# Full-width products in the triangular inverse, widened norm sums and grid rounding of the decayed keys and queries in the delta-attention pipeline

A Trainium2 kernel in raw Bass, reviewed for correctness before it was run.

## The reference

~~~python
import numpy as np
import jax
import jax.numpy as jnp
def _softmax(x, axis=-1):
    return jax.nn.softmax(x, axis=axis)
def _gelu(x):
    return jax.nn.gelu(x, approximate=True)
def _silu(x):
    return jax.nn.silu(x)
def _sigmoid(x):
    return jax.nn.sigmoid(x)
def _layernorm(x, axis=-1, eps=1e-05):
    m = jnp.mean(x, axis=axis, keepdims=True)
    v = jnp.var(x, axis=axis, keepdims=True)
    return (x - m) / jnp.sqrt(v + eps)
def _scatter_add(tgt, idx, src, axis=0):
    return tgt.at[idx].add(src)
def _segment_sum(src, seg, n):
    return jax.ops.segment_sum(src, seg, n)
kernel_name = 'mk_seq_postln_d1_jaxref_r8_1e1d17'
def setup_inputs(seed: int=0):
    np.random.seed(seed)
    _w = jnp.asarray
    def _L0_attn_setup():
        import jax, jax.numpy as jnp
        import numpy as np
        B, S, D = (2, 256, 256)
        H, HD = (32, 128)
        P = H * HD
        K = 4
        F_ = 1024
        EPS = 1e-06
        def _rmsnorm(x, w, eps=EPS):
            xf = x.astype(jnp.float32)
            y = xf * jax.lax.rsqrt(jnp.mean(xf * xf, axis=-1, keepdims=True) + eps)
            return (y * w).astype(x.dtype)
        def _short_conv(x, w):
            k = w.shape[1]
            xp = jnp.pad(x, ((0, 0), (k - 1, 0), (0, 0)))
            y = sum((xp[:, j:j + x.shape[1], :] * w[:, j] for j in range(k)))
            return jax.nn.silu(y)
        def _l2norm(x, eps=1e-06):
            return x * jax.lax.rsqrt(jnp.sum(x * x, axis=-1, keepdims=True) + eps)
        def _kda(q, k, v, g, beta):
            scale = q.shape[-1] ** (-0.5)
            q = _l2norm(q) * scale
            k = _l2norm(k)
            tm = lambda a: jnp.swapaxes(a, 0, 1)
            qs, ks_, vs, gs, bs = (tm(q), tm(k), tm(v), tm(g), tm(beta))
            bsz, h, hd = (q.shape[0], q.shape[2], q.shape[3])
            S0 = jnp.zeros((bsz, h, hd, hd), jnp.float32)
            def step(St, inp):
                qt, kt, vt, gt, bt = inp
                St = St * jnp.exp(gt)[..., None]
                err = jnp.einsum('bhk,bhkv->bhv', kt, St)
                St = St + bt[..., None, None] * kt[..., None] * (vt - err)[..., None, :]
                ot = jnp.einsum('bhk,bhkv->bhv', qt, St)
                return (St, ot)
            _, o = jax.lax.scan(step, S0, (qs, ks_, vs, gs, bs))
            return jnp.swapaxes(o, 0, 1)
        key = jax.random.key(seed)
        ks = jax.random.split(key, 20)
        std = 0.02
        inp = {'x': jax.random.normal(ks[0], (B, S, D), jnp.float32), 'norm1_w': jnp.ones((D,), jnp.float32), 'wq': jax.random.normal(ks[1], (D, P), jnp.float32) * std, 'wk': jax.random.normal(ks[2], (D, P), jnp.float32) * std, 'wv': jax.random.normal(ks[3], (D, P), jnp.float32) * std, 'conv_q': jax.random.normal(ks[4], (P, K), jnp.float32) * 0.5, 'conv_k': jax.random.normal(ks[5], (P, K), jnp.float32) * 0.5, 'conv_v': jax.random.normal(ks[6], (P, K), jnp.float32) * 0.5, 'f_a': jax.random.normal(ks[7], (D, HD), jnp.float32) * std, 'f_b': jax.random.normal(ks[8], (HD, P), jnp.float32) * std, 'A_log': jnp.log(jax.random.uniform(ks[9], (H,), jnp.float32, 1.0, 16.0)), 'dt_bias': jnp.zeros((P,), jnp.float32), 'b_w': jax.random.normal(ks[10], (D, H), jnp.float32) * std, 'g_a': jax.random.normal(ks[11], (D, HD), jnp.float32) * std, 'g_b': jax.random.normal(ks[12], (HD, P), jnp.float32) * std, 'onorm_w': jnp.ones((HD,), jnp.float32), 'wo': jax.random.normal(ks[13], (P, D), jnp.float32) * std, 'norm2_w': jnp.ones((D,), jnp.float32), 'w1': jax.random.normal(ks[14], (D, F_), jnp.float32) * std, 'w2': jax.random.normal(ks[15], (F_, D), jnp.float32) * std, 'w3': jax.random.normal(ks[16], (D, F_), jnp.float32) * std}
        return inp
    _L0_attn_in = _L0_attn_setup()
    def _L0_ffn_setup():
        import jax, jax.numpy as jnp
        import numpy as np
        HIDDEN = 256
        INTER = 704
        B, S = (2, 256)
        def _ternary(key, shape):
            return jax.random.randint(key, shape, -1, 2).astype(jnp.float32)
        key = jax.random.key(seed)
        ks = jax.random.split(key, 7)
        x = jax.random.normal(ks[0], (B, S, HIDDEN), dtype=jnp.float32)
        gate_w = _ternary(ks[1], (INTER, HIDDEN))
        up_w = _ternary(ks[2], (INTER, HIDDEN))
        down_w = _ternary(ks[3], (HIDDEN, INTER))
        gate_s = jax.random.uniform(ks[4], (INTER,), minval=0.01, maxval=0.1, dtype=jnp.float32)
        up_s = jax.random.uniform(ks[5], (INTER,), minval=0.01, maxval=0.1, dtype=jnp.float32)
        down_s = jax.random.uniform(ks[6], (HIDDEN,), minval=0.01, maxval=0.1, dtype=jnp.float32)
        return {'x': x, 'gate_w': gate_w, 'up_w': up_w, 'down_w': down_w, 'gate_s': gate_s, 'up_s': up_s, 'down_s': down_s}
    _L0_ffn_in = _L0_ffn_setup()
    _d = {'L0_attn_x': _L0_attn_in['x'], 'L0_attn_norm1_w': _L0_attn_in['norm1_w'], 'L0_attn_wq': _L0_attn_in['wq'], 'L0_attn_wk': _L0_attn_in['wk'], 'L0_attn_wv': _L0_attn_in['wv'], 'L0_attn_conv_q': _L0_attn_in['conv_q'], 'L0_attn_conv_k': _L0_attn_in['conv_k'], 'L0_attn_conv_v': _L0_attn_in['conv_v'], 'L0_attn_f_a': _L0_attn_in['f_a'], 'L0_attn_f_b': _L0_attn_in['f_b'], 'L0_attn_A_log': _L0_attn_in['A_log'], 'L0_attn_dt_bias': _L0_attn_in['dt_bias'], 'L0_attn_b_w': _L0_attn_in['b_w'], 'L0_attn_g_a': _L0_attn_in['g_a'], 'L0_attn_g_b': _L0_attn_in['g_b'], 'L0_attn_onorm_w': _L0_attn_in['onorm_w'], 'L0_attn_wo': _L0_attn_in['wo'], 'L0_attn_norm2_w': _L0_attn_in['norm2_w'], 'L0_attn_w1': _L0_attn_in['w1'], 'L0_attn_w2': _L0_attn_in['w2'], 'L0_attn_w3': _L0_attn_in['w3'], 'L0_ffn_gate_w': _L0_ffn_in['gate_w'], 'L0_ffn_up_w': _L0_ffn_in['up_w'], 'L0_ffn_down_w': _L0_ffn_in['down_w'], 'L0_ffn_gate_s': _L0_ffn_in['gate_s'], 'L0_ffn_up_s': _L0_ffn_in['up_s'], 'L0_ffn_down_s': _L0_ffn_in['down_s']}
    _x0 = _d['L0_attn_x']
    _d['L0_attn_x'] = jax.random.normal(jax.random.fold_in(jax.random.key(seed), 1), (8, 256, 256), dtype=_x0.dtype)
    del _x0
    return _d
def reference(L0_attn_x, L0_attn_norm1_w, L0_attn_wq, L0_attn_wk, L0_attn_wv, L0_attn_conv_q, L0_attn_conv_k, L0_attn_conv_v, L0_attn_f_a, L0_attn_f_b, L0_attn_A_log, L0_attn_dt_bias, L0_attn_b_w, L0_attn_g_a, L0_attn_g_b, L0_attn_onorm_w, L0_attn_wo, L0_attn_norm2_w, L0_attn_w1, L0_attn_w2, L0_attn_w3, L0_ffn_gate_w, L0_ffn_up_w, L0_ffn_down_w, L0_ffn_gate_s, L0_ffn_up_s, L0_ffn_down_s):
    def _L0_attn_ref(x, norm1_w, wq, wk, wv, conv_q, conv_k, conv_v, f_a, f_b, A_log, dt_bias, b_w, g_a, g_b, onorm_w, wo, norm2_w, w1, w2, w3):
        import jax, jax.numpy as jnp
        import numpy as np
        B, S, D = (2, 256, 256)
        H, HD = (32, 128)
        P = H * HD
        K = 4
        F_ = 1024
        EPS = 1e-06
        def _rmsnorm(x, w, eps=EPS):
            xf = x.astype(jnp.float32)
            y = xf * jax.lax.rsqrt(jnp.mean(xf * xf, axis=-1, keepdims=True) + eps)
            return (y * w).astype(x.dtype)
        def _short_conv(x, w):
            k = w.shape[1]
            xp = jnp.pad(x, ((0, 0), (k - 1, 0), (0, 0)))
            y = sum((xp[:, j:j + x.shape[1], :] * w[:, j] for j in range(k)))
            return jax.nn.silu(y)
        def _l2norm(x, eps=1e-06):
            return x * jax.lax.rsqrt(jnp.sum(x * x, axis=-1, keepdims=True) + eps)
        def _kda(q, k, v, g, beta):
            scale = q.shape[-1] ** (-0.5)
            q = _l2norm(q) * scale
            k = _l2norm(k)
            tm = lambda a: jnp.swapaxes(a, 0, 1)
            qs, ks_, vs, gs, bs = (tm(q), tm(k), tm(v), tm(g), tm(beta))
            bsz, h, hd = (q.shape[0], q.shape[2], q.shape[3])
            S0 = jnp.zeros((bsz, h, hd, hd), jnp.float32)
            def step(St, inp):
                qt, kt, vt, gt, bt = inp
                St = St * jnp.exp(gt)[..., None]
                err = jnp.einsum('bhk,bhkv->bhv', kt, St)
                St = St + bt[..., None, None] * kt[..., None] * (vt - err)[..., None, :]
                ot = jnp.einsum('bhk,bhkv->bhv', qt, St)
                return (St, ot)
            _, o = jax.lax.scan(step, S0, (qs, ks_, vs, gs, bs))
            return jnp.swapaxes(o, 0, 1)
        bsz, seq, _ = x.shape
        h = _rmsnorm(x, norm1_w)
        q = _short_conv(h @ wq, conv_q).reshape(bsz, seq, H, HD)
        k = _short_conv(h @ wk, conv_k).reshape(bsz, seq, H, HD)
        v = _short_conv(h @ wv, conv_v).reshape(bsz, seq, H, HD)
        g = (h @ f_a @ f_b).reshape(bsz, seq, H, HD).astype(jnp.float32)
        g = g + dt_bias.reshape(H, HD)
        g = -jnp.exp(A_log)[:, None] * jax.nn.softplus(g)
        beta = jax.nn.sigmoid((h @ b_w).astype(jnp.float32))
        o = _kda(q.astype(jnp.float32), k.astype(jnp.float32), v.astype(jnp.float32), g, beta)
        gate = (h @ g_a @ g_b).reshape(bsz, seq, H, HD)
        og = o * jax.nn.sigmoid(gate.astype(jnp.float32))
        og = og * jax.lax.rsqrt(jnp.mean(og * og, axis=-1, keepdims=True) + EPS)
        o = (og * onorm_w).astype(x.dtype).reshape(bsz, seq, P)
        x = x + o @ wo
        h2 = _rmsnorm(x, norm2_w)
        ffn = jax.nn.silu(h2 @ w1) * (h2 @ w3) @ w2
        return x + ffn
    def _L0_ffn_ref(x, gate_w, up_w, down_w, gate_s, up_s, down_s):
        import jax, jax.numpy as jnp
        import numpy as np
        HIDDEN = 256
        INTER = 704
        B, S = (2, 256)
        def _ternary(key, shape):
            return jax.random.randint(key, shape, -1, 2).astype(jnp.float32)
        b, s, h = x.shape
        xf = x.reshape(b * s, h)
        g = jnp.einsum('th,ih->ti', xf, gate_w) * gate_s
        u = jnp.einsum('th,ih->ti', xf, up_w) * up_s
        hdn = jax.nn.silu(g) * u
        out = jnp.einsum('ti,hi->th', hdn, down_w) * down_s
        return out.reshape(b, s, -1)
    x = L0_attn_x
    x = _layernorm(x + _L0_attn_ref(x, L0_attn_norm1_w, L0_attn_wq, L0_attn_wk, L0_attn_wv, L0_attn_conv_q, L0_attn_conv_k, L0_attn_conv_v, L0_attn_f_a, L0_attn_f_b, L0_attn_A_log, L0_attn_dt_bias, L0_attn_b_w, L0_attn_g_a, L0_attn_g_b, L0_attn_onorm_w, L0_attn_wo, L0_attn_norm2_w, L0_attn_w1, L0_attn_w2, L0_attn_w3), axis=-1)
    x = _layernorm(x + _L0_ffn_ref(x, L0_ffn_gate_w, L0_ffn_up_w, L0_ffn_down_w, L0_ffn_gate_s, L0_ffn_up_s, L0_ffn_down_s), axis=-1)
    return x
_drawn_inputs = setup_inputs
def setup_inputs(seed=0):
    import zlib
    import numpy as np
    out = dict(_drawn_inputs(seed))
    spreads = {'L0_attn_norm1_w': (1.0, 0.2),
     'L0_attn_dt_bias': (0.0, 0.8),
     'L0_attn_onorm_w': (1.0, 0.2),
     'L0_attn_norm2_w': (1.0, 0.6)}
    factors = {'L0_attn_f_a': 8.0,
     'L0_attn_f_b': 8.0,
     'L0_attn_g_a': 6.688,
     'L0_attn_g_b': 6.688,
     'L0_attn_w1': 2.713,
     'L0_attn_w2': 2.685,
     'L0_attn_w3': 2.69}
    for name, (base, spread) in spreads.items():
        noise = np.random.default_rng([zlib.crc32(name.encode()), seed]).standard_normal(out[name].shape)
        drawn = base * np.exp(spread * noise) if base else spread * noise
        out[name] = jnp.asarray(drawn.astype(out[name].dtype))
    for name, factor in factors.items():
        out[name] = (out[name] * factor).astype(out[name].dtype)
    return out
~~~

## The kernel before

This version passed the check below.

Parts that the change does not touch are left out, as marked.

~~~python
from contextlib import ExitStack
import concourse.bass as bass
from concourse import mybir
F32 = mybir.dt.float32
I32 = mybir.dt.int32
ALU = mybir.AluOpType
ACT = mybir.ActivationFunctionType
P = 128
B, S, D = 8, 256, 256
H, HD, TAPS = 32, 128, 4
FF, INTER = 1024, 704
TOK = B * S
TILES = TOK // P
KD = D // P
PAIRS = B // 2
COLS = 2 * S
CH = COLS // P
STEPS = H * PAIRS
LEVELS = 7
HALF = P // 2
EPS = 1e-6
LN_EPS = 1e-5
FK = FF // P
IK = -(-INTER // P)
BIG = 1e17
def need(eng, sem, value):
    if not isinstance(value, int) or value > 0:
        eng.wait_ge(sem, value)
def capped(steps):
    return min(steps, STEPS) if isinstance(steps, int) else steps
def halves(ap, m, second):
    return ap.rearrange("p (r two m) -> p r two m", two=2, m=m)[:, :, second, :]
def delta_kernel(nc, ins, out):
    with ExitStack() as top:
        def sb(name, shape, dt=F32, ctx=top):
            return ctx.enter_context(nc.sbuf_tensor(name, shape, dt))
        def sem(name):
            return top.enter_context(nc.semaphore(name))
        bank = [top.enter_context(nc.psum_tensor(f"bank{i}", [P, 512], F32)) for i in range(8)]
        y_sb = sb("y_sb", [P, TILES, D])
        ident = sb("ident", [P, P])
        n2w = sb("n2w", [P, KD])
        powers = sb("powers", [P, 2, TILES])
        onorm = sb("onorm", [P, 1])
        with ExitStack() as att:
            with nc.allow_non_contiguous_dma(reason="small vectors, once"):
                attention(nc, ins, att, bank, y_sb, ident, n2w, powers, onorm)
        with ExitStack() as ffn:
            with nc.allow_non_contiguous_dma(reason="small vectors, once"):
                feed_forward(nc, ins, out, ffn, bank, y_sb, ident, n2w, powers)
def attention(nc, ins, ctx, bank, y_sb, ident, n2w, powers, onorm):
    def sb(name, shape, dt=F32):
        return ctx.enter_context(nc.sbuf_tensor(name, shape, dt))
    def sem(name):
        return ctx.enter_context(nc.semaphore(name))
    hT = sb("hT", [P, KD, TOK])
    faT = sb("faT", [P, TOK])
    gaT = sb("gaT", [P, TOK])
    masks = sb("masks", [P, LEVELS, HALF], I32)
    ones = sb("ones", [P, 1])
    conv_all = sb("conv_all", [P, 3, H, TAPS])
    dt_all = sb("dt_all", [P, H])
    negA_all = sb("negA_all", [P, H])
    beta_all = sb("beta_all", [P, TILES, H])
    L = sb("L", [P, LEVELS, CH * P])
    Pm = sb("Pm", [P, LEVELS, CH * P])
    with ExitStack() as pro:
        def psb(name, shape, dt=F32):
            return pro.enter_context(nc.sbuf_tensor(name, shape, dt))
        def psem(name):
            return pro.enter_context(nc.semaphore(name))
        h_tok = psb("h_tok", [P, TILES, D])
        sq = psb("sq", [P, D])
        ssq = psb("ssq", [P, TILES])
        ms = psb("ms", [P, TILES])
        rs = psb("rs", [P, TILES])
        n1w = psb("n1w", [P, KD])
        fa = psb("fa", [P, KD, HD])
        ga = psb("ga", [P, KD, HD])
        bw = psb("bw", [P, KD, H])
        beta_th = psb("beta_th", [P, CH, H])
# ... lines 82 to 97 left out
        with nc.Block() as block:
            @block.sync
            def _(sp):
# ... lines 101 to 112 left out
                sp.dma_start(dt_all[:, :], ins["L0_attn_dt_bias"].rearrange("(h p) -> p h", p=P)).then_inc(w_in, 16)
                sp.dma_start(negA_all[:, :], ins["L0_attn_A_log"].rearrange("(o h) -> o h", o=1).to_broadcast([P, H])
                             ).then_inc(w_in, 16)
                sp.wait_ge(w_in, 16 * 13)
            @block.gpsimd
            def _(pool):
                pool.memset(powers[:, 0, :], 0.5).then_inc(const_set, 1)
                pool.memset(powers[:, 1, :], -0.5).then_inc(const_set, 1)
                pool.memset(ones[:, :], 1.0).then_inc(const_set, 1)
                pool.memset(L[:, :, :], 0.0).then_inc(cleared, 1)
                pool.wait_ge(const_set, 2)
# ... lines 124 to 126 left out
            def _(act):
# ... lines 128 to 133 left out
                for g in range(PAIRS):
                    for k in range(KD):
                        act.wait_ge(hT_mm, KD * g + k + 1)
                        act.activation(hT[:, k, g * COLS:(g + 1) * COLS], bank[k][:, :], ACT.Copy,
                                       scale=n1w[:, k:k + 1]).then_inc(hT_done, 1)
                    act.wait_ge(beta_mm, g + 1)
                    act.wait_ge(beta_done, g) if g else None
                    act.activation(beta_th[:, :, :], bank[4][:, 0:CH * H].rearrange("p (n h) -> p n h", n=CH), ACT.Tanh,
                                   scale=0.5).then_inc(beta_tanh, 1)
            @block.vector
            def _(dve):
                dve.memset(Pm[:, :, :], 0.0)
                dve.wait_ge(squares_done, TILES)
                dve.tensor_scalar(ms[:, :], ssq[:, :], 1.0 / D, EPS, ALU.mult, ALU.add).then_inc(ms_done, 1)
                dve.wait_ge(negA_exp, 1)
                dve.tensor_scalar(negA_all[:, :], negA_all[:, :], -1.0, None, ALU.mult)
                dve.wait_ge(rs_done, 1)
                for i in range(TILES):
                    dve.tensor_scalar(h_tok[:, i, :], y_sb[:, i, :], rs[:, i:i + 1], None, ALU.mult).then_inc(h_done, 1)
                for g in range(PAIRS):
                    for i, dst in enumerate((faT, gaT)):
# ... lines 155 to 157 left out
                    dve.tensor_scalar(beta_all[:, CH * g:CH * (g + 1), :], beta_th[:, :, :], 0.5, 0.5, ALU.mult,
                                      ALU.add).then_inc(beta_done, 1)
            @block.tensor
            def _(pe):
# ... lines 162 to 209 left out
    X = sb("X", [P, 2, 2, CH * P])
    BT = sb("BT", [P, 2, CH * P])
# ... lines 212 to 224 left out
    PJ, AB, PB, XB, MB = bank[0:2], bank[2:4], bank[4], bank[5], bank[6:8]
# ... lines 226 to 247 left out
    o_turned, oT_ready, y_mm, y_added = sem("o_turned"), sem("oT_ready"), sem("y_mm"), sem("y_added")
    def chunk(n):
        return slice(n * P, (n + 1) * P)
    def ab_view(l):
# ... lines 252 to 257 left out
    with nc.Block() as block:
        @block.sync
        def _(sp):
            def load_fb(h):
                sp.dma_start(f_b[:, :], ins["L0_attn_f_b"][:, bass.ts(h, HD)]).then_inc(fb_in, 16)
            def load_qkv(h):
                for i, name in enumerate("kqv"):
                    sp.dma_start(w_qkv[:, i, :, :],
                                 ins[f"L0_attn_w{name}"].rearrange("(k p) c -> p k c", p=P)[:, :, bass.ts(h, HD)]
                                 ).then_inc(qkv_in, 16)
            def load_gb(h):
                sp.dma_start(g_b[:, :], ins["L0_attn_g_b"][:, bass.ts(h, HD)]).then_inc(gb_in, 16)
            def load_wo(h):
                sp.dma_start(w_o[:, :], ins["L0_attn_wo"][bass.ts(h, HD), :]).then_inc(wo_in, 16)
            load_fb(0)
            load_qkv(0)
# ... lines 274 to 284 left out
            sp.wait_ge(qkv_in, 48 * H)
        @block.tensor
        def _(pe):
            def decay_projection(g, k, t):
# ... lines 289 to 292 left out
                elif k == 1:
                    need(pe, conv_ready[2], t + 2)
                else:
                    pe.wait_ge(g_x, PAIRS * g + k - 1)
                pe.matmul(PJ[b][:, :], f_b[:, :], faT[:, k * COLS:(k + 1) * COLS], start=True, stop=True
                          ).then_inc(g_mm, 1)
            def project(i, t, j, g):
                s, pair = t + 1, (j + 1) % 4
                if i == 0:
                    if j == 3:
                        pe.wait_ge(qkv_in, 48 * (g + 1))
                        pe.wait_ge(g_x, PAIRS * (g + 1))
                    need(pe, conv_ready[2], s)
                elif i == 1:
                    if j == 3:
                        pe.wait_ge(g_x, PAIRS * (g + 1) - 1)
                    need(pe, gate_ready, t)
                else:
                    pe.wait_ge(conv_ready[0], s + 1)
                for k in range(KD):
                    mm = pe.matmul(PJ[i % 2][:, :], w_qkv[:, i, k, :], hT[:, k, pair * COLS:(pair + 1) * COLS],
                                   start=(k == 0), stop=(k == KD - 1))
                mm.then_inc(proj_mm[i], 1)
            def sums(t):
                s = t + 1
                pe.wait_ge(squares_ready, s + 1)
                pe.wait_ge(qk_ready, s + 1)
                need(pe, y_added, 2 * (t - 1))
                for a in range(3):
                    for n in range(CH):
                        mm = pe.matmul(MB[1][:, CH * a + n:CH * a + n + 1], prods[:, a, chunk(n)], ones[:, :],
                                       start=True, stop=True)
                mm.then_inc(sums_mm, 1)
            def turn_v(t):
                pe.wait_ge(silu_ready[2], t + 2)
                pe.wait_ge(sums_ready, t + 2)
                for n in range(CH):
                    mm = pe.transpose(MB[1][:, chunk(n)], v_silu[:, chunk(n)], ident[:, :])
                mm.then_inc(v_turned, 1)
            def pairs_level(l, t, q):
                m = 1 << l
                if l == 0:
                    pe.wait_ge(kq_init, t + 1)
                    need(pe, b_ready, 7 * t - 1)
                else:
                    pe.wait_ge(kq_up, 7 * t + l)
                    pe.wait_ge(ks_up, 7 * t + l)
                    need(pe, b_ready, 7 * t + l - 1)
                for n in range(CH):
                    rhs = kq[:, q, :, chunk(n)].rearrange("p k (r two m) -> p k r two m", two=2, m=m)[:, :, :, 1, :]
                    mm = pe.matmul(ab_view(l)[:, :, n, :], ksuf[:, q, chunk(n)], rhs, start=True, stop=True)
                mm.then_inc(ab_mm, 1)
            def inverse_p(l, t, q):
                m = 1 << l
                pe.wait_ge(l_ready, 7 * t + l + 1)
                if l == 0:
                    pe.wait_ge(x_init, t + 1)
                else:
                    pe.wait_ge(x_up, 7 * t + l)
                need(pe, p_ready, 7 * t + l)
                for n in range(CH):
                    mm = pe.matmul(PB[:, n * HALF:(n + 1) * HALF], L[:, l, chunk(n)],
                                   halves(X[:, q, 0, chunk(n)], m, 0), start=True, stop=True)
                mm.then_inc(p_mm, 1)
            def inverse_x(l, t, q):
                m = 1 << l
                pe.wait_ge(p_ready, 7 * t + l + 1)
                need(pe, x_up, 7 * t + l)
                for n in range(CH):
                    if l < LEVELS - 1:
                        pe.matmul(XB[:, n * HALF:(n + 1) * HALF], X[:, q, 1, chunk(n)],
                                  halves(Pm[:, l, chunk(n)], m, 0), start=True, stop=True)
                    mm = pe.matmul(XB[:, (CH + n) * HALF:(CH + n + 1) * HALF], Pm[:, l, chunk(n)],
                                   halves(X[:, q, 1, chunk(n)], m, 1), start=True, stop=True)
                mm.then_inc(x_mm, 1)
            def gate(t, j, hd):
                pair = (j - 1) % 4
                if j == 1:
                    pe.wait_ge(gb_in, 16 * (hd + 1))
                if j == 3:
                    need(pe, g_x, capped(PAIRS * (hd + 2) - 1))
                pe.wait_ge(conv_ready[1], capped(t + 1))
                for n in range(CH):
                    c = pair * COLS + n * P
                    mm = pe.matmul(PJ[1][:, chunk(n)], gaT[:, c:c + P], g_b[:, :], start=True, stop=True)
                mm.then_inc(gate_mm, 1)
            def turn_k(t, q):
                pe.wait_ge(ks_up, 7 * t)
                pe.wait_ge(r_ready, capped(t + 1))
                for b in range(2):
                    mm = pe.transpose(MB[1][:, chunk(b)], ksuf[:, q, chunk(2 * b)], ident[:, :])
                mm.then_inc(k_turned, 1)
            def first_u(t, q):
                pe.wait_ge(x_up, 7 * t)
                pe.wait_ge(r_ready, t)
                need(pe, z_ready, t - 1)
                for b in range(2):
                    mm = pe.matmul(MB[0][:, chunk(b)], X[:, q, 1, chunk(2 * b)], r_tok[:, q, 2 * b, :],
                                   start=True, stop=True)
                mm.then_inc(u0_mm, 1)
            def first_state(t):
                pe.wait_ge(k_ready, t)
                pe.wait_ge(u0_ready, t)
                for b in range(2):
                    mm = pe.matmul(MB[0][:, chunk(b)], k_tok[:, b, :], u_tok[:, 2 * b, :], start=True, stop=True)
                mm.then_inc(s1_mm, 1)
            def state_k(t, q):
                pe.wait_ge(s1_ready, t)
                pe.wait_ge(kq_up, 7 * t)
                for b in range(2):
                    mm = pe.matmul(MB[0][:, chunk(b)], kq[:, q, 0, chunk(2 * b + 1)], state[:, b, :],
                                   start=True, stop=True)
                mm.then_inc(ks0_mm, 1)
            def second_u(t, q):
                pe.wait_ge(r1_ready, t)
                for b in range(2):
                    mm = pe.matmul(MB[0][:, chunk(b)], X[:, q, 1, chunk(2 * b + 1)], r1[:, b, :], start=True, stop=True)
                mm.then_inc(u1_mm, 1)
            def outputs(t, q):
                pe.wait_ge(u1_ready, t)
                pe.wait_ge(b_ready, 7 * t)
                for n in range(CH):
                    mm = pe.matmul(MB[0][:, chunk(n)], BT[:, q, chunk(n)], u_tok[:, n, :], start=True, stop=(n % 2 == 0))
                    if n % 2:
                        mm = pe.matmul(MB[0][:, chunk(n)], kq[:, q, 1, chunk(n)], state[:, n // 2, :],
                                       start=False, stop=True)
                mm.then_inc(o_mm, 1)
            def turn_o(t):
                pe.wait_ge(o_ready, t - 1)
                pe.wait_ge(k_ready, capped(t))
                for n in range(CH):
                    mm = pe.transpose(MB[1][:, chunk(n)], o_tok[:, n, :], ident[:, :])
                mm.then_inc(o_turned, 1)
            def output_product(t, j, hd, i):
# ... lines 427 to 513 left out
        def _(act):
# ... lines 515 to 523 left out
            def decay_of_step(t, j, g):
                pair, o = (j + 1) % 4, (j + 1) % 2
                if j == 3:
                    act.wait_ge(soft_ready, g + 1)
                    act.wait_ge(head_ready, g + 1)
                need(act, kq_init, t)
                need(act, kq_up, 7 * (t - 1) + 1)
                need(act, ks_up, 7 * (t - 1) + 1)
                act.activation(decay[:, o, :], soft[:, pair * COLS:(pair + 1) * COLS], ACT.Exp,
                               scale=negA_h[:, :]).then_inc(decay_ready, 1)
            def last_tap(i, t, j, g):
                act.wait_ge(proj_mm[i], t + 2)
                need(act, silu_ready[i], t + 1)
                if i == 0 and j == 3:
                    act.wait_ge(head_ready, g + 1)
                act.activation(conv[:, i, :], PJ[i % 2][:, :], ACT.Copy, scale=conv_h[:, i, TAPS - 1:TAPS]
                               ).then_inc(tap3[i], 1)
            def tanh(i, t):
                act.wait_ge(conv_ready[i], t + 2)
                act.activation(th[:, i, :], conv[:, i, :], ACT.Tanh, scale=0.5).then_inc(tanh_ready[i], 1)
            def squares(t):
                act.wait_ge(silu_ready[0], t + 2)
                act.wait_ge(silu_ready[1], t + 2)
                need(act, sums_mm, t + 1)
                act.activation(prods[:, 0, :], ksuf[:, squares.o, :], ACT.Square)
                act.activation(prods[:, 1, :], q_silu[:, :], ACT.Square).then_inc(squares_ready, 1)
            def minus_p(l, t):
                act.wait_ge(p_mm, 7 * t + l + 1)
                act.activation(halves(Pm[:, l, :], 1 << l, 0),
                               PB[:, 0:CH * HALF].rearrange("p (r m) -> p r m", m=1 << l), ACT.Copy, scale=-1.0
                               ).then_inc(p_ready, 1)
            def slot(t, j, hd, front=False, middle=False, back=False, outp=False, ahead=False):
                o = (j + 1) % 2
                g = hd + 1
                if front:
                    decay_of_step(t, j, g)
                if back:
                    minus_p(6, t - 1)
                    act.wait_ge(gate_mm, t)
                    need(act, z_ready, t - 1)
                    act.activation(gate_th[:, :, :], PJ[1][:, :].rearrange("p (n v) -> p n v", n=CH), ACT.Tanh,
                                   scale=0.5).then_inc(gate_ready, 1)
                    act.wait_ge(k_turned, t)
                    need(act, s1_mm, t - 1)
                    act.activation(k_tok[:, :, :], MB[1][:, 0:2 * P].rearrange("p (b d) -> p b d", b=2), ACT.Copy
                                   ).then_inc(k_ready, 1)
                if front:
                    last_tap(0, t, j, g)
                if middle:
                    minus_p(0, t)
                if back:
                    act.wait_ge(u0_mm, t)
                    need(act, o_mm, t - 1)
                    act.activation(u_tok[:, 0:CH:2, :], MB[0][:, 0:2 * P].rearrange("p (b d) -> p b d", b=2), ACT.Copy
                                   ).then_inc(u0_ready, 1)
                if front:
# ... lines 580 to 583 left out
                if outp:
                    act.wait_ge(o_turned, t - 1)
                    act.activation(o_T[:, :], MB[1][:, :], ACT.Copy, scale=onorm[:, :]).then_inc(oT_ready, 1)
                if back:
                    act.wait_ge(s1_mm, t)
                    act.activation(state[:, :, :], MB[0][:, 0:2 * P].rearrange("p (b d) -> p b d", b=2), ACT.Copy
                                   ).then_inc(s1_ready, 1)
                if front:
# ... lines 592 to 604 left out
                if back:
                    act.wait_ge(u1_mm, t)
                    act.activation(u_tok[:, 1:CH:2, :], MB[0][:, 0:2 * P].rearrange("p (b d) -> p b d", b=2), ACT.Copy
                                   ).then_inc(u1_ready, 1)
                if middle:
# ... lines 610 to 630 left out
        def _(dve):
            def decay_bias(g):
                dve.tensor_copy(dt_h[:, :], dt_all[:, bass.ds(g, 1)])
                dve.drain()
            def decay_x(g, k):
                b = (k + 1) % 2
                dve.wait_ge(g_mm, PAIRS * g + k + 1)
                need(dve, decay_ready, PAIRS * (g - 1) + k + 1)
                dve.tensor_scalar(soft[:, k * COLS:(k + 1) * COLS], PJ[b][:, :], dt_h[:, :], None, ALU.add
                                  ).then_inc(g_x, 1)
            def decay_exp1(g):
                dve.wait_ge(g_exp, PAIRS * (g + 1))
                dve.tensor_scalar(expx[:, :], expx[:, :], BIG, 1.0, ALU.min, ALU.add).then_inc(exp1_ready, 1)
            def decay_soft(g):
                dve.wait_ge(ln_ready, g + 1)
                need(dve, decay_ready, PAIRS * g)
                dve.tensor_tensor(soft[:, :], soft[:, :], expx[:, :], ALU.max).then_inc(soft_ready, 1)
            def head_scalars(g):
                need(dve, decay_ready, PAIRS * g)
                need(dve, tap3[2], PAIRS * g)
                dve.tensor_copy(negA_h[:, :], negA_all[:, bass.ds(g, 1)])
                dve.tensor_copy(beta_h[:, :].unsqueeze(2), beta_all[:, :, bass.ds(g, 1)])
                dve.tensor_copy(conv_h[:, :, :].unsqueeze(2), conv_all[:, :, bass.ds(g, 1), :]).then_inc(head_ready, 1)
                dve.drain()
            def taps(i, t):
                dve.wait_ge(tap3[i], t + 2)
                acc = conv[:, i, :].rearrange("p (b s) -> p b s", b=2)
                src = PJ[i % 2][:, :].rearrange("p (b s) -> p b s", b=2)
                for back in range(1, TAPS):
                    w = conv_h[:, i, TAPS - 1 - back:TAPS - back]
                    op = dve.scalar_tensor_tensor(out=acc[:, :, back:], in0=src[:, :, :S - back], scalar=w,
                                                  in1=acc[:, :, back:], op0=ALU.mult, op1=ALU.add)
                    if back < TAPS - 1:
                        dve.drain()
                op.then_inc(conv_ready[i], 1)
            def silu(i, t, dst):
                dve.wait_ge(tanh_ready[i], t + 2)
                if i == 0:
                    need(dve, k_turned, t)
                if i == 1:
                    need(dve, squares_ready, t + 1)
                    need(dve, qk_ready, t + 1)
                if i == 2:
                    need(dve, v_turned, t + 1)
                dve.scalar_tensor_tensor(out=dst, in0=th[:, i, :], scalar=1.0, in1=conv[:, i, :], op0=ALU.add,
                                         op1=ALU.mult).then_inc(silu_ready[i], 1)
            def norms(t, j):
                pair = (j + 1) % 4
                dve.wait_ge(sums_mm, t + 2)
                need(dve, rho_ready, t + 1)
                need(dve, bt_init, t + 1)
                need(dve, x_init, t + 1)
                dve.tensor_scalar(sk4[:, :], MB[1][:, 0:CH], 4 * EPS, 0.25, ALU.add, ALU.mult)
                dve.tensor_scalar(rk[:, :], MB[1][:, 0:CH], 4 * EPS, None, ALU.add)
                dve.tensor_scalar(sq_eps[:, pair, :], MB[1][:, CH:2 * CH], 4 * EPS, 4 * HD * EPS, ALU.add, ALU.mult)
                dve.tensor_copy(qk_diag[:, :], MB[1][:, 2 * CH:3 * CH])
                dve.drain()
                dve.reciprocal(rk[:, :], rk[:, :])
                dve.drain()
                dve.tensor_tensor(gamma[:, :], rk[:, :], beta_h[:, CH * pair:CH * (pair + 1)], ALU.mult
                                  ).then_inc(sums_ready, 1)
            def scaled_v(t, o):
                dve.wait_ge(v_turned, t + 2)
                dve.wait_ge(rho_ready, t + 2)
                need(dve, u0_mm, t)
                dve.tensor_tensor(r_tok[:, o, :, :], MB[1][:, :].rearrange("p (n v) -> p n v", n=CH),
                                  rho[:, :].unsqueeze(2).to_broadcast([P, CH, HD]), ALU.mult).then_inc(r_ready, 1)
            def first_kq(t, o):
                dve.wait_ge(decay_ready, t + 2)
                need(dve, o_mm, t)
                dve.tensor_tensor(kq[:, o, 0, :], ksuf[:, o, :], decay[:, o, :], ALU.mult)
                dve.tensor_tensor(kq[:, o, 1, :], q_silu[:, :], decay[:, o, :], ALU.mult).then_inc(kq_init, 1)
            def level(l, t, q):
                m = 1 << l
                dve.wait_ge(ab_mm, 7 * t + l + 1)
                if l:
                    dve.wait_ge(total_up, 6 * t + l)
                    dve.wait_ge(b_ready, 7 * t + l)
                else:
                    dve.wait_ge(bt_init, t + 1)
                need(dve, p_mm, 7 * (t - 1) + l + 1)
                step = 2 if l == LEVELS - 1 else 1
                view = kq[:, q, :, :].rearrange("p k (r two m) -> p k r two m", two=2, m=m)[:, :, step - 1::step, 1, :]
                tot = total(q, l).rearrange("p (r two) -> p r two", two=2)[:, step - 1::step, 0]
                r = tot.shape[1]
                dve.tensor_tensor(view, view, tot.unsqueeze(1).unsqueeze(3).to_broadcast([P, 2, r, m]), ALU.mult
                                  ).then_inc(kq_up, 1)
                mask = masks[:, l, :].rearrange("p (r m) -> p r m", m=m).unsqueeze(1).to_broadcast([P, CH, HALF // m, m])
                for i, dst, done in ((0, L[:, l, :], l_ready), (1, BT[:, q, :], b_ready)):
                    out = dst.rearrange("p (n r two m) -> p n r two m", n=CH, two=2, m=m)[:, :, :, 1, :]
                    src = ab_view(l)[:, i, :, :].rearrange("p n (r m) -> p n r m", m=m)
                    dve.copy_predicated(out, mask, src).then_inc(done, 1)
            def x_update(l, t, q):
                m = 1 << l
                dve.wait_ge(x_mm, 7 * t + l + 1)
                if l == 0:
                    dve.wait_ge(x_init, t + 1)
                if l < LEVELS - 1:
                    x = X[:, q, :, :]
                    both = bass.AP(x.tensor, x.offset, [list(x.ap[0]), [CH * P + m, 2], [2 * m, CH * P // (2 * m)], [1, m]])
                    src = XB[:, :].rearrange("p (w r m) -> p w r m", w=2, m=m)
                else:
                    both = halves(X[:, q, 1, :], m, 1)
                    src = XB[:, CH * HALF:].rearrange("p (r m) -> p r m", m=m)
                dve.tensor_tensor(both, src, both, ALU.add).then_inc(x_up, 1)
            def y_add(t, j, i):
                tile = CH * ((j - 2) % 4) + 2 * i
                dve.wait_ge(y_mm, 2 * (t - 2) + i + 1)
                y = y_sb[:, tile:tile + 2, :]
                dve.tensor_tensor(y, MB[1][:, :].rearrange("p (n d) -> p n d", n=2), y, ALU.add).then_inc(y_added, 1)
            def slot(t, j, hd, front=False, middle=False, back=False, outp=False, ahead=False):
                q, o = j % 2, (j + 1) % 2
                g = hd + 1
                if front and j == 3:
                    head_scalars(g)
                if ahead:
                    decay_bias(g)
                if middle:
                    level(0, t, q)
                if outp:
                    dve.wait_ge(ssq_ready, t - 1)
                    dve.scalar_tensor_tensor(out=f_arg[:, :], in0=z_ssq[:, :], scalar=1.0 / HD,
                                             in1=sq_eps[:, (j - 2) % 4, :], op0=ALU.mult, op1=ALU.add
                                             ).then_inc(f_arg_ready, 1)
                if back:
# ... lines 756 to 762 left out
                if outp:
                    dve.wait_ge(f_ready, t - 1)
                    dve.tensor_tensor(o_tok[:, :, :], z_tok[:, :, :],
                                      f_norm[:, :].unsqueeze(2).to_broadcast([P, CH, HD]), ALU.mult).then_inc(o_ready, 1)
                if middle:
                    level(2, t, q)
# ... lines 769 to 774 left out
                if front:
                    silu(1, t, q_silu[:, :])
                    taps(2, t)
                if outp:
# ... lines 779 to 785 left out
                if back:
                    dve.wait_ge(ks0_mm, t)
                    dve.tensor_tensor(r1[:, :, :], r_tok[:, o, 1:CH:2, :],
                                      MB[0][:, 0:2 * P].rearrange("p (b d) -> p b d", b=2), ALU.subtract
                                      ).then_inc(r1_ready, 1)
                if ahead:
# ... lines 792 to 807 left out
                if back:
# ... lines 809 to 811 left out
                    dve.scalar_tensor_tensor(out=z_tok[:, :, :], in0=gate_th[:, :, :], scalar=1.0,
                                             in1=MB[0][:, :].rearrange("p (n v) -> p n v", n=CH), op0=ALU.add,
                                             op1=ALU.mult).then_inc(z_ready, 1)
                if front:
# ... lines 816 to 825 left out
            decay_exp1(0)
            decay_soft(0)
            run_slots(dve, slot)
        @block.gpsimd
        def _(pool):
            def level(l, t, q):
                m = 1 << l
                pool.wait_ge(ab_mm, 7 * t + l + 1)
                if l == 0:
                    pool.wait_ge(kq_init, t + 1)
                tot = total(q, l).rearrange("p (r two) -> p r two", two=2)
                if l < LEVELS - 1:
                    if l:
                        pool.wait_ge(total_up, 6 * t + l)
                    pool.tensor_tensor(total(q, l + 1), tot[:, :, 0], tot[:, :, 1], ALU.mult).then_inc(total_up, 1)
                step = 2 if l == LEVELS - 1 else 1
                view = ksuf[:, q, :].rearrange("p (r two m) -> p r two m", two=2, m=m)[:, 0::step, 0, :]
                tot = tot[:, 0::step, 1]
                pool.tensor_tensor(view, view, tot.unsqueeze(2).to_broadcast([P, tot.shape[1], m]), ALU.mult
                                   ).then_inc(ks_up, 1)
            def wide(cols):
                return cols[:, :].unsqueeze(2).to_broadcast([P, CH, P])
            def slot(t, j, hd, front=False, middle=False, back=False, outp=False, ahead=False):
                q, o = j % 2, (j + 1) % 2
                eye = ident[:, :].unsqueeze(1).to_broadcast([P, CH, P])
                if outp:
                    pool.wait_ge(f_arg_ready, t - 1)
                    pool.tensor_tensor(f_norm[:, :], f_arg[:, :], powers[:, 1, 0:CH], ALU.pow).then_inc(f_ready, 1)
                if middle:
                    for l in range(4):
                        level(l, t, q)
                if front:
                    pool.wait_ge(silu_ready[0], t + 2)
                    pool.wait_ge(silu_ready[1], t + 2)
                    need(pool, sums_mm, t + 1)
                    pool.tensor_tensor(prods[:, 2, :], ksuf[:, o, :], q_silu[:, :], ALU.mult).then_inc(qk_ready, 1)
                if middle:
                    level(4, t, q)
                    level(5, t, q)
                if front:
                    pool.wait_ge(sums_ready, t + 2)
                    need(pool, r_ready, t + 1)
                    pool.tensor_tensor(rho[:, :], sk4[:, :], powers[:, 0, 0:CH], ALU.pow).then_inc(rho_ready, 1)
                if middle:
                    level(6, t, q)
                if front:
# ... lines 872 to 876 left out
                    need(pool, o_mm, t)
                    pool.tensor_tensor(BT[:, o, :].rearrange("p (n i) -> p n i", n=CH), eye, wide(qk_diag), ALU.mult
                                       ).then_inc(bt_init, 1)
            run_slots(pool, slot)
def run_slots(eng, slot):
    full = dict(front=True, middle=True, back=True, outp=True)
    slot(-1, 3, -1, front=True)
    slot(0, 0, 0, front=True, middle=True)
    slot(1, 1, 0, front=True, middle=True, back=True)
    with eng.Fori(0, H - 1) as h:
        for i in range(PAIRS):
            slot(PAIRS * h + 2 + i, (2 + i) % PAIRS, h + (2 + i) // PAIRS, ahead=(i == 0), **full)
    slot(STEPS - 2, 2, H - 1, **full)
    slot(STEPS - 1, 3, H - 1, middle=True, back=True, outp=True)
    slot(STEPS, 0, H, back=True, outp=True)
    slot(STEPS + 1, 1, H, outp=True)
def feed_forward(nc, ins, out, ctx, bank, y_sb, ident, n2w, powers):
    def sb(name, shape, dt=F32):
        return ctx.enter_context(nc.sbuf_tensor(name, shape, dt))
    def sem(name):
        return ctx.enter_context(nc.semaphore(name))
    LASTI = INTER - (IK - 1) * P
# ... lines 899 to 932 left out
    UNITS = FK + IK
# ... lines 934 to 937 left out
    with nc.Block() as block:
        @block.sync
        def _(sp):
# ... lines 941 to 954 left out
            with sp.Fori(1, PAIRS) as g:
                sp.wait_ge(res_done, 4 * g - 2)
                sp.dma_start(xin[:, :, :], xr[:, bass.ts(g, CH), :]).then_inc(x_in, 16)
                sp.wait_ge(ln_done, 2 * g)
                sp.dma_start(outr[:, bass.ts(g - 1, CH), :], fin[:, :, :]).then_inc(out_done, 16)
            sp.wait_ge(ln_done, 2 * PAIRS)
            sp.dma_start(outr[:, TILES - CH:TILES, :], fin[:, :, :]).then_inc(out_done, 16)
# ... lines 962 to 1020 left out
        def _(act):
            for n in range(3 * IK):
# ... lines 1023 to 1028 left out
                else:
                    act.activation(down_T[0:rows(c), c, :], bank[n % 8][0:rows(c), 0:D], ACT.Copy).then_inc(w_copied, 1)
            def group(g):
                need(act, ms_done, g)
# ... lines 1033 to 1072 left out
        def _(dve):
# ... lines 1074 to 1083 left out
            def layernorm(dst, count, out_wait):
# ... lines 1085 to 1089 left out
                dve.drain()
                dve.tensor_scalar(var[:, :].unsqueeze(2), mv[:, :, 1:2], LN_EPS, None, ALU.add).then_inc(var_done, 1)
                dve.wait_ge(rstd_done, count)
                need(dve, out_done, out_wait)
# ... lines 1094 to 1098 left out
            def group(g):
                dve.wait_ge(ssq_done, g + 1)
                dve.tensor_scalar(ms[:, :], ssq[:, :], 1.0 / D, EPS, ALU.mult, ALU.add).then_inc(ms_done, 1)
                dve.wait_ge(rs_done, g + 1)
                need(dve, turned, 4 * g)
# ... lines 1104 to 1140 left out
INPUTS = ["L0_attn_x", "L0_attn_norm1_w", "L0_attn_wq", "L0_attn_wk", "L0_attn_wv", "L0_attn_conv_q", "L0_attn_conv_k",
# ... lines 1142 to 1145 left out
def kernel(**inputs):
# ... lines 1147 to 1151 left out
    def give(name, a):
        a = np.ascontiguousarray(a)
        arrays[f"in_{name}"] = a
        aps[name] = nc.dram_tensor(f"in_{name}", a.shape, mybir.dt.from_np(a.dtype), kind="ExternalInput").ap()
# ... lines 1156 to 1160 left out
    out = nc.dram_tensor("out_0", (B, S, D), F32, kind="ExternalOutput").ap()
# ... lines 1162 to 1165 left out
~~~

## The change

The inverse stage stops gathering half-blocks as matmul operands. Each product now covers a whole 128-column chunk, and the evacuations pick out the halves they need; the second inverse product goes into the `PB` bank once the first one there has been read. The norm sums use a 96-column `ones` operand at a spacing of 32 columns, and `norms` reads one column from each group. Decayed keys and queries are passed through an add and subtract of `GRID`, so that negligible values become exact zeros before they reach the matmuls.

~~~diff
--- before.py
+++ after.py
@@ -22,8 +22,10 @@
 LN_EPS = 1e-5
 FK = FF // P
 IK = -(-INTER // P)
 BIG = 1e17
+GAP, WIDE = 32, 96
+GRID = 1e-11
 def need(eng, sem, value):
     if not isinstance(value, int) or value > 0:
         eng.wait_ge(sem, value)
 def capped(steps):
@@ -56,9 +58,9 @@
     hT = sb("hT", [P, KD, TOK])
     faT = sb("faT", [P, TOK])
     gaT = sb("gaT", [P, TOK])
     masks = sb("masks", [P, LEVELS, HALF], I32)
-    ones = sb("ones", [P, 1])
+    ones = sb("ones", [P, WIDE])
     conv_all = sb("conv_all", [P, 3, H, TAPS])
     dt_all = sb("dt_all", [P, H])
     negA_all = sb("negA_all", [P, H])
     beta_all = sb("beta_all", [P, TILES, H])
@@ -319,10 +321,10 @@
                 pe.wait_ge(qk_ready, s + 1)
                 need(pe, y_added, 2 * (t - 1))
                 for a in range(3):
                     for n in range(CH):
-                        mm = pe.matmul(MB[1][:, CH * a + n:CH * a + n + 1], prods[:, a, chunk(n)], ones[:, :],
-                                       start=True, stop=True)
+                        c = GAP * (CH * a + n)
+                        mm = pe.matmul(MB[1][:, c:c + WIDE], prods[:, a, chunk(n)], ones[:, :], start=True, stop=True)
                 mm.then_inc(sums_mm, 1)
             def turn_v(t):
                 pe.wait_ge(silu_ready[2], t + 2)
                 pe.wait_ge(sums_ready, t + 2)
@@ -342,29 +344,24 @@
                     rhs = kq[:, q, :, chunk(n)].rearrange("p k (r two m) -> p k r two m", two=2, m=m)[:, :, :, 1, :]
                     mm = pe.matmul(ab_view(l)[:, :, n, :], ksuf[:, q, chunk(n)], rhs, start=True, stop=True)
                 mm.then_inc(ab_mm, 1)
             def inverse_p(l, t, q):
-                m = 1 << l
                 pe.wait_ge(l_ready, 7 * t + l + 1)
                 if l == 0:
                     pe.wait_ge(x_init, t + 1)
                 else:
                     pe.wait_ge(x_up, 7 * t + l)
                 need(pe, p_ready, 7 * t + l)
                 for n in range(CH):
-                    mm = pe.matmul(PB[:, n * HALF:(n + 1) * HALF], L[:, l, chunk(n)],
-                                   halves(X[:, q, 0, chunk(n)], m, 0), start=True, stop=True)
+                    mm = pe.matmul(PB[:, chunk(n)], L[:, l, chunk(n)], X[:, q, 0, chunk(n)], start=True, stop=True)
                 mm.then_inc(p_mm, 1)
             def inverse_x(l, t, q):
-                m = 1 << l
                 pe.wait_ge(p_ready, 7 * t + l + 1)
                 need(pe, x_up, 7 * t + l)
                 for n in range(CH):
                     if l < LEVELS - 1:
-                        pe.matmul(XB[:, n * HALF:(n + 1) * HALF], X[:, q, 1, chunk(n)],
-                                  halves(Pm[:, l, chunk(n)], m, 0), start=True, stop=True)
-                    mm = pe.matmul(XB[:, (CH + n) * HALF:(CH + n + 1) * HALF], Pm[:, l, chunk(n)],
-                                   halves(X[:, q, 1, chunk(n)], m, 1), start=True, stop=True)
+                        pe.matmul(XB[:, chunk(n)], X[:, q, 1, chunk(n)], Pm[:, l, chunk(n)], start=True, stop=True)
+                    mm = pe.matmul(PB[:, chunk(n)], Pm[:, l, chunk(n)], X[:, q, 1, chunk(n)], start=True, stop=True)
                 mm.then_inc(x_mm, 1)
             def gate(t, j, hd):
                 pair = (j - 1) % 4
                 if j == 1:
@@ -548,10 +545,9 @@
                 act.activation(prods[:, 0, :], ksuf[:, squares.o, :], ACT.Square)
                 act.activation(prods[:, 1, :], q_silu[:, :], ACT.Square).then_inc(squares_ready, 1)
             def minus_p(l, t):
                 act.wait_ge(p_mm, 7 * t + l + 1)
-                act.activation(halves(Pm[:, l, :], 1 << l, 0),
-                               PB[:, 0:CH * HALF].rearrange("p (r m) -> p r m", m=1 << l), ACT.Copy, scale=-1.0
+                act.activation(halves(Pm[:, l, :], 1 << l, 0), halves(PB[:, :], 1 << l, 0), ACT.Copy, scale=-1.0
                                ).then_inc(p_ready, 1)
             def slot(t, j, hd, front=False, middle=False, back=False, outp=False, ahead=False):
                 o = (j + 1) % 2
                 g = hd + 1
@@ -679,12 +675,14 @@
                 dve.wait_ge(sums_mm, t + 2)
                 need(dve, rho_ready, t + 1)
                 need(dve, bt_init, t + 1)
                 need(dve, x_init, t + 1)
-                dve.tensor_scalar(sk4[:, :], MB[1][:, 0:CH], 4 * EPS, 0.25, ALU.add, ALU.mult)
-                dve.tensor_scalar(rk[:, :], MB[1][:, 0:CH], 4 * EPS, None, ALU.add)
-                dve.tensor_scalar(sq_eps[:, pair, :], MB[1][:, CH:2 * CH], 4 * EPS, 4 * HD * EPS, ALU.add, ALU.mult)
-                dve.tensor_copy(qk_diag[:, :], MB[1][:, 2 * CH:3 * CH])
+                kk, qq, qk = (MB[1][:, GAP * CH * a:GAP * CH * (a + 1)].rearrange("p (n g) -> p n g", g=GAP)[:, :, 0]
+                              for a in range(3))
+                dve.tensor_scalar(sk4[:, :], kk, 4 * EPS, 0.25, ALU.add, ALU.mult)
+                dve.tensor_scalar(rk[:, :], kk, 4 * EPS, None, ALU.add)
+                dve.tensor_scalar(sq_eps[:, pair, :], qq, 4 * EPS, 4 * HD * EPS, ALU.add, ALU.mult)
+                dve.tensor_copy(qk_diag[:, :], qk)
                 dve.drain()
                 dve.reciprocal(rk[:, :], rk[:, :])
                 dve.drain()
                 dve.tensor_tensor(gamma[:, :], rk[:, :], beta_h[:, CH * pair:CH * (pair + 1)], ALU.mult
@@ -698,9 +696,11 @@
             def first_kq(t, o):
                 dve.wait_ge(decay_ready, t + 2)
                 need(dve, o_mm, t)
                 dve.tensor_tensor(kq[:, o, 0, :], ksuf[:, o, :], decay[:, o, :], ALU.mult)
-                dve.tensor_tensor(kq[:, o, 1, :], q_silu[:, :], decay[:, o, :], ALU.mult).then_inc(kq_init, 1)
+                dve.tensor_tensor(kq[:, o, 1, :], q_silu[:, :], decay[:, o, :], ALU.mult)
+                dve.drain()
+                dve.tensor_scalar(kq[:, o, :, :], kq[:, o, :, :], GRID, -GRID, ALU.add, ALU.add).then_inc(kq_init, 1)
             def level(l, t, q):
                 m = 1 << l
                 dve.wait_ge(ab_mm, 7 * t + l + 1)
                 if l:
@@ -712,10 +712,11 @@
                 step = 2 if l == LEVELS - 1 else 1
                 view = kq[:, q, :, :].rearrange("p k (r two m) -> p k r two m", two=2, m=m)[:, :, step - 1::step, 1, :]
                 tot = total(q, l).rearrange("p (r two) -> p r two", two=2)[:, step - 1::step, 0]
                 r = tot.shape[1]
-                dve.tensor_tensor(view, view, tot.unsqueeze(1).unsqueeze(3).to_broadcast([P, 2, r, m]), ALU.mult
-                                  ).then_inc(kq_up, 1)
+                dve.tensor_tensor(view, view, tot.unsqueeze(1).unsqueeze(3).to_broadcast([P, 2, r, m]), ALU.mult)
+                dve.drain()
+                dve.tensor_scalar(view, view, GRID, -GRID, ALU.add, ALU.add).then_inc(kq_up, 1)
                 mask = masks[:, l, :].rearrange("p (r m) -> p r m", m=m).unsqueeze(1).to_broadcast([P, CH, HALF // m, m])
                 for i, dst, done in ((0, L[:, l, :], l_ready), (1, BT[:, q, :], b_ready)):
                     out = dst.rearrange("p (n r two m) -> p n r two m", n=CH, two=2, m=m)[:, :, :, 1, :]
                     src = ab_view(l)[:, i, :, :].rearrange("p n (r m) -> p n r m", m=m)
@@ -725,15 +726,12 @@
                 dve.wait_ge(x_mm, 7 * t + l + 1)
                 if l == 0:
                     dve.wait_ge(x_init, t + 1)
                 if l < LEVELS - 1:
-                    x = X[:, q, :, :]
-                    both = bass.AP(x.tensor, x.offset, [list(x.ap[0]), [CH * P + m, 2], [2 * m, CH * P // (2 * m)], [1, m]])
-                    src = XB[:, :].rearrange("p (w r m) -> p w r m", w=2, m=m)
-                else:
-                    both = halves(X[:, q, 1, :], m, 1)
-                    src = XB[:, CH * HALF:].rearrange("p (r m) -> p r m", m=m)
-                dve.tensor_tensor(both, src, both, ALU.add).then_inc(x_up, 1)
+                    x = halves(X[:, q, 0, :], m, 0)
+                    dve.tensor_tensor(x, halves(XB[:, :], m, 0), x, ALU.add)
+                x = halves(X[:, q, 1, :], m, 1)
+                dve.tensor_tensor(x, halves(PB[:, :], m, 1), x, ALU.add).then_inc(x_up, 1)
             def y_add(t, j, i):
                 tile = CH * ((j - 2) % 4) + 2 * i
                 dve.wait_ge(y_mm, 2 * (t - 2) + i + 1)
                 y = y_sb[:, tile:tile + 2, :]
@@ -840,10 +838,11 @@
                     pool.tensor_tensor(total(q, l + 1), tot[:, :, 0], tot[:, :, 1], ALU.mult).then_inc(total_up, 1)
                 step = 2 if l == LEVELS - 1 else 1
                 view = ksuf[:, q, :].rearrange("p (r two m) -> p r two m", two=2, m=m)[:, 0::step, 0, :]
                 tot = tot[:, 0::step, 1]
-                pool.tensor_tensor(view, view, tot.unsqueeze(2).to_broadcast([P, tot.shape[1], m]), ALU.mult
-                                   ).then_inc(ks_up, 1)
+                pool.tensor_tensor(view, view, tot.unsqueeze(2).to_broadcast([P, tot.shape[1], m]), ALU.mult)
+                pool.drain()
+                pool.tensor_scalar(view, view, GRID, -GRID, ALU.add, ALU.add).then_inc(ks_up, 1)
             def wide(cols):
                 return cols[:, :].unsqueeze(2).to_broadcast([P, CH, P])
             def slot(t, j, hd, front=False, middle=False, back=False, outp=False, ahead=False):
                 q, o = j % 2, (j + 1) % 2
~~~

## The check

The check is the build for the chip, then a run in the instruction-level simulator with its race detector on. The run must end, and the outputs must be finite and agree with the reference within bounds. The ways it can end:

A. it passes
B. a data race: two accesses to the same memory (SBUF, PSUM or DRAM) that nothing orders, a PSUM bank conflict among them
C. a semaphore race: a wait that different increments can meet, or an increment or clear that is not ordered with a wait and can change what the wait sees
D. deadlock or hang: instructions wait on each other for ever, whether the build finds the cycle, the simulator stops, or the run times out
E. NaN or inf turns up in an output or on the way
F. wrong values: finite, but they differ from the reference by more than the check allows
G. a read of memory that was never written or still holds another tile's data, or an access out of bounds
H. the build refuses the kernel: no space, an operand or instruction that the hardware rules do not allow, or a check of the builder such as low-precision accumulation
I. the chip stops the program with an error

## The review, before the run

**PSUM bank `PB` (highest risk).** Before, `PB` had one writer, `inverse_p`, and one reader, `minus_p` on ScalarE, so `need(pe, p_ready, 7 * t + l)` was a complete guard. Now `inverse_x` also writes `PB[:, chunk(n)]`, and `x_update` on VectorE reads `halves(PB[:, :], m, 1)`. The orderings are:

- `minus_p(l)` read, then `inverse_x(l)` write: `pe.wait_ge(p_ready, 7 * t + l + 1)`. Safe.
- `inverse_x(l)` write, then `x_update(l)` read: `x_mm`, `7 * t + l + 1`. Safe.
- `x_update(l)` read, then `inverse_p(l+1)` write, same step: `pe.wait_ge(x_up, 7 * t + l)` in the `else` branch. Safe for levels 1 to 6.
- `x_update(6, t-1)` read, then `inverse_p(0, t)` write: the `l == 0` branch waits only on `l_ready >= 7t+1`, `x_init >= t+1` and `p_ready >= 7t`. None of these is `x_up >= 7t`.

At t = 1 those waits are `l_ready >= 8`, `x_init >= 2` and `p_ready >= 7`; the missing one is `x_up >= 7`. `p_ready` 7 says only that ScalarE has read `PB`. `l_ready` 8 comes from `level(0, t, q)`, which VectorE issues near the top of its slot. `x_update(6, t-1)` must follow `minus_p(6, t - 1)`, which ScalarE runs in the `back` part of slot t. The first `back` block on VectorE stands after `level(0, t, q)`, so `l_ready` does not cover that read. `x_init` belongs to the previous slot's front work.

An indirect cover would be `first_u`, which waits `x_up >= 7t`, if TensorE issued it before `inverse_p(0, t)`. The TensorE slot body is not shown. ScalarE consumes `minus_p(0, t)` before the `u0_mm` copy, and `first_u` depends on later VectorE work, so `inverse_p(0, t)` most likely comes first. The old `XB` consumer was guarded by `need(pe, x_up, 7 * t + l)` in `inverse_x`. That wait comes too late for the read that moved to `PB`. The result would be a TensorE write against a VectorE read of one bank, and `minus_p(0, t)` on ScalarE could meet the same read.

**`XB`.** Written whole for levels 0 to 5 and read in even halves. `need(pe, x_up, ...)` still guards it. Level 6 neither writes nor reads it.

**Inverse algebra.** `X` is block diagonal at size m and the odd halves of `Pm` stay zero from the memset. The extra columns are therefore zeros or are never read. Shapes in `minus_p` and `x_update` match at [128, 256/m, m]. `x_up` still rises once per level, at levels 0 to 5 on the second of two in-order VectorE instructions.

**`MB[1]` sums.** The last start is 32·11 = 352 and its end is 448, inside 512. Column 32k is last written by matmul k, in TensorE order with `start=True`. The other readers of the bank already covered columns 0 to 11, so widening creates no new pair. `ones` is memset whole.

**SBUF.** `ones` grows by 380 bytes per partition; the visible tensors leave room.

**Rounding passes.** Each in-place `tensor_scalar` follows a `drain()`, and `kq_init`, `kq_up` and `ks_up` keep one increment per former increment, moved to the last instruction. Consumers wait on those same counts.

**Numerics.** The fp32 spacing near 1e-11 is about 9e-19. Larger values suffer only about an ulp of rounding; smaller ones move by at most about 4e-19. This is negligible against the keys and queries. No new division or overflow appears.

**Build.** `pool.drain()` and `pool.tensor_scalar` are not seen elsewhere in the visible code. The views have at most three free dimensions, as the accepted `tensor_tensor` calls do.

**Least trusted place:** the `l == 0` branch of `inverse_p`, for reuse of `PB` across steps.

A 25%, B 62%, C 1%, D 2%, E 1%, F 4%, G 1%, H 3%, I 1%.

Forecast: B.

## The result

The version failed with a data race.

~~~text
PsumBankConflict: PSUM bank conflict (core 0): DVE READ(bank4) and the earlier PE WRITE(bank4) both use PSUM bank 4, partitions 0-31, and nothing orders them: the earlier instruction is PE instruction #255 and engine DVE is only synchronized with PE instructions through #244. Two engines may not access one 2048-byte PSUM bank within the same 32-partition quadrant at the same time, reads included and whether or not their bytes overlap (here partitions 0-127 on PE and 0-127 on DVE): the bank is one single-ported RAM per partition and the hardware does not arbitrate. On trn2 the NEFF runs to completion and NRT reports TRAINIUM_NC_ERROR_TYPE_PSUM_COLLISION (NRT_EXEC_COMPLETED_WITH_ERR, code 1004), a colliding read can return corrupted data and a colliding Activation or DVE write is mostly dropped; measured for every pairing of a PE write, an Activation read or write and a DVE read or write in one block, clean across quadrants and across banks. Order the two with a semaphore wait, or put them on different banks. (neuron-cc's scheduler fences such pairs, in a pass concourse does not run; Tile serializes the accesses to each PSUM bank.)
Prior Instruction I-606 :  PE Matmult out=[dt.float32@bank4_set+256:[[512, 128], [1, 128]]] in=[dt.float32@X_set+1280:[[2048, 128], [1, 128]], dt.float32@L_set+256:[[3584, 128], [1, 128]]] start_tensor_calc=True stop_tensor_calc=True tile_size=(128, 128) tile_position=(0, 0) 
Current Instruction I-3224 : DVE TensorTensor wait:S[x_mm]>=7 out=[dt.float32@X_set+576:[[2048, 128], [128, 4], [1, 64]]] in=[dt.float32@bank4_set+64:[[512, 128], [128, 4], [1, 64]], dt.float32@X_set+576:[[2048, 128], [128, 4], [1, 64]]] op=AluOpType.add  update:S[x_up]++1
~~~

## The repair

A later version passed the same check. Against the failing version:

~~~diff
--- before.py
+++ after.py
@@ -342,21 +342,19 @@
                     need(pe, b_ready, 7 * t + l - 1)
                 for n in range(CH):
                     rhs = kq[:, q, :, chunk(n)].rearrange("p k (r two m) -> p k r two m", two=2, m=m)[:, :, :, 1, :]
                     mm = pe.matmul(ab_view(l)[:, :, n, :], ksuf[:, q, chunk(n)], rhs, start=True, stop=True)
                 mm.then_inc(ab_mm, 1)
             def inverse_p(l, t, q):
                 pe.wait_ge(l_ready, 7 * t + l + 1)
                 if l == 0:
                     pe.wait_ge(x_init, t + 1)
-                else:
-                    pe.wait_ge(x_up, 7 * t + l)
-                need(pe, p_ready, 7 * t + l)
+                need(pe, x_up, 7 * t + l)
                 for n in range(CH):
                     mm = pe.matmul(PB[:, chunk(n)], L[:, l, chunk(n)], X[:, q, 0, chunk(n)], start=True, stop=True)
                 mm.then_inc(p_mm, 1)
             def inverse_x(l, t, q):
                 pe.wait_ge(p_ready, 7 * t + l + 1)
                 need(pe, x_up, 7 * t + l)
                 for n in range(CH):
                     if l < LEVELS - 1:
                         pe.matmul(XB[:, chunk(n)], X[:, q, 1, chunk(n)], Pm[:, l, chunk(n)], start=True, stop=True)
~~~

## Why

**The fault.** `PB` is `bank[4]`. In the old code of this block, as far as it is shown, `inverse_p` was its only writer and `minus_p` on ScalarE its only reader. `need(pe, p_ready, 7 * t + l)` was therefore the whole guard against overwriting it too early.

Full-width products no longer fit two to a bank: each takes 4 × 128 = 512 fp32 columns. The change moves the second product of `inverse_x` into `PB`. VectorE now reads it there with `dve.tensor_tensor(x, halves(PB[:, :], m, 1), x, ALU.add).then_inc(x_up, 1)`. `PB` gained a reader, and `inverse_p` at `l == 0` gained no wait for it.

**The operands name the pair.**

- VectorE writes `X_set+576`. One row of `X` is 2 × 2 × 512 elements, so 576 = 512 + 64: q = 0, second half of the pair, m = 64, level 6. `S[x_mm]>=7` is 7·0 + 6 + 1. This is `x_update(6, 0, 0)`.
- TensorE reads `L_set+256`, which is level 0, chunk 2. It also reads `X_set+1280` = 1024 + 256, so q = 1 and the step is odd. The step is 1: a later one would need `inverse_x(0, 1)`, which already waits for `x_up` 7, and this VectorE instruction gives that increment. This is `inverse_p(0, 1, 1)`, n = 2.

**The order of events.** `inverse_p(0, 1)` waits for `l_ready` 8, `x_init` 2 and `p_ready` 7.

- `p_ready` 7 means that `minus_p(6, 0)` has read the bank.
- `l_ready` 8 comes from `level(0, 1)` on VectorE. TensorE got past that wait while the level-6 add was still to come, so `level(0, 1)` stands before that add in VectorE's order.
- `first_u(1)` waits for `x_up` 7, so it must stand after `inverse_p(0, 1)` on TensorE and gives no cover.

VectorE's own wait on `x_mm` orders it after `inverse_x(6, 0)` and nothing later. The tool puts its knowledge of TensorE at #244, and the write is #255.

The bytes collide too. The write covers columns 256–383. The read covers 64 columns from 64, 192, 320 and 448, so both use 320–383. With `start=True` the level-6 product is replaced there.

**The repair.** `need(pe, x_up, 7 * t + l)` now stands for every level. At t = 1, l = 0 it waits for count 7, which is the increment of `x_update(6, 0)`; `x_up` rises seven times per step. At t = 0, l = 0 the value is 0 and no wait is emitted. This cures the fault, because the write now follows the read. It also holds back `p_mm` 8, and with it the read by `minus_p(0, 1)`, which no wait shown in the failing version orders against the VectorE read.

Dropping `need(pe, p_ready, 7 * t + l)` is safe but not part of the cure. `x_up` 7t + l implies `x_mm` 7t + l, and that `inverse_x` had waited for `p_ready` 7t + l.

The wider norm sums and the `GRID` passes are untouched by the repair and passed with it. They have nothing to do with the failure.

**Not settled.** The run does not show whether wrong values would have reached the output, since it stopped at the conflict. Why chunk 2 is the one reported is also open.

## On a chip

Yes, if the two accesses meet in time: the Trainium skill's "PSUM — Partial Sum Buffer" says that a TensorE write and a VectorE read of one bank and quadrant are not arbitrated, raise `PSUM_COLLISION` (status 1004) and can give the reader wrong data. By the code, a write that merely lands first also does harm, because columns 320–383 hold another product when `x_update` adds them into `X`. No chip run of this kernel is shown.

## The review in hindsight

The review was right in letter, place and mechanism. The deciding step was to list each reader of `PB` against the wait of the next writer, and to find at `inverse_p(0, t)` that "the missing one is `x_up >= 7`". It put numbers to t = 1, and the run failed at exactly that step. It also saw that the old guard in `inverse_x` "comes too late for the read that moved to `PB`", and the repair puts the same wait into `inverse_p` as well.

Two links were inferences, and the review gave B 62%. The place of `x_update(6, t-1)` after `level(0, t, q)` on VectorE was taken from the first `back` block. The claim that `inverse_p(0, t)` comes before `first_u` leaned on ScalarE's order and on `first_u` needing later VectorE work, neither of which fixes TensorE's order. The tool message bears out both: TensorE had passed `l_ready` 8 before the add ran, and a preceding `first_u(1)` would have ordered the pair.

The checks on the `MB[1]` sums, the rounding passes, numerics and build stand, since the passing version keeps all those lines.

## What to carry to other kernels

When a buffer or PSUM bank takes over a second product, list its readers again and check that each later writer is ordered after every one of them; a wait that was complete for one reader may not cover another engine's read. Check the first trip of the next step apart from the inner levels, since branches such as `l == 0` often carry different waits. A wait that stands on a later write, as `x_up` did in `inverse_x`, does not protect an earlier write to the same bank.
